# Feed-forward weight prefetch, weight splitting and hidden products moved earlier in the schedule

A Trainium2 kernel in raw Bass, reviewed for correctness before it was run.

## The reference

~~~python
import numpy as np
import jax
import jax.numpy as jnp
def _softmax(x, axis=-1):
    return jax.nn.softmax(x, axis=axis)
def _gelu(x):
    return jax.nn.gelu(x, approximate=True)
def _silu(x):
    return jax.nn.silu(x)
def _sigmoid(x):
    return jax.nn.sigmoid(x)
def _layernorm(x, axis=-1, eps=1e-05):
    m = jnp.mean(x, axis=axis, keepdims=True)
    v = jnp.var(x, axis=axis, keepdims=True)
    return (x - m) / jnp.sqrt(v + eps)
def _scatter_add(tgt, idx, src, axis=0):
    return tgt.at[idx].add(src)
def _segment_sum(src, seg, n):
    return jax.ops.segment_sum(src, seg, n)
kernel_name = 'mk_decoder_postln_d1_seqx_r8_066f24'
def setup_inputs(seed: int=0):
    np.random.seed(seed)
    _w = jnp.asarray
    def _rec_inputs():
        import jax
        import jax.numpy as jnp
        _rk = jax.random.key(seed)
        x = 0.01048 + 0.1018 * jax.random.normal(jax.random.fold_in(_rk, 1), (4, 256, 256), jnp.float32)
        _lenS = 256 - jax.random.randint(jax.random.fold_in(_rk, 7), (4,), 0, max(1, 256 // 4) + 1, jnp.int32)
        _lenS2 = 256 - jax.random.randint(jax.random.fold_in(_rk, 8), (4,), 0, max(1, 256 // 4) + 1, jnp.int32)
        _ctx_512P = jax.random.normal(jax.random.fold_in(_rk, 11), (4, 16, 64), jnp.float32)
        _ctx_512c = jax.random.dirichlet(jax.random.fold_in(_rk, 511), 0.3 * jnp.ones((16,), jnp.float32), (4, 256))
        _ctx_512t = jnp.einsum('bsk,bkd->bsd', _ctx_512c, _ctx_512P)
        _ctx_512t = _ctx_512t * jax.lax.rsqrt(jnp.mean(jnp.square(_ctx_512t)) + 1e-12) * 0.953939
        ctx_512 = -0.000292821 + 1.00034 * (_ctx_512t + 0.3 * jax.random.normal(jax.random.fold_in(_rk, 611), (4, 256, 64), jnp.float32))
        return (x, ctx_512)
    x, ctx_512 = _rec_inputs()
    def _L0_attn_setup():
        import jax, jax.numpy as jnp
        import numpy as np
        EMBED_DIM = 256
        N_HEADS = 16
        HEAD_DIM = EMBED_DIM // N_HEADS
        B, T = (2, 256)
        def rope(x, pos):
            half = HEAD_DIM // 2
            freqs = 10000.0 ** (-jnp.arange(half, dtype=jnp.float32) / half)
            theta = pos[:, None].astype(jnp.float32) * freqs[None, :]
            sin = jnp.sin(theta)[None, None, :, :]
            cos = jnp.cos(theta)[None, None, :, :]
            x1 = x[..., 0::2]
            x2 = x[..., 1::2]
            return jnp.concatenate([x1 * cos - x2 * sin, x1 * sin + x2 * cos], axis=-1)
        key = jax.random.key(seed)
        k1, k2, k3, k4, k5 = jax.random.split(key, 5)
        bound_qkv = 1.0 / np.sqrt(EMBED_DIM)
        return {'x': jax.random.normal(k1, (B, T, EMBED_DIM), dtype=jnp.float32), 'w_qkv': jax.random.uniform(k2, (3 * EMBED_DIM, EMBED_DIM), minval=-bound_qkv, maxval=bound_qkv), 'b_qkv': jax.random.uniform(k3, (3 * EMBED_DIM,), minval=-bound_qkv, maxval=bound_qkv), 'w_out': jax.random.uniform(k4, (EMBED_DIM, EMBED_DIM), minval=-bound_qkv, maxval=bound_qkv), 'b_out': jax.random.uniform(k5, (EMBED_DIM,), minval=-bound_qkv, maxval=bound_qkv)}
    _L0_attn_all = _L0_attn_setup()
    _L0_attn_in = {k: v for k, v in _L0_attn_all.items() if k in ('w_qkv', 'b_qkv', 'w_out', 'b_out')}
    del _L0_attn_all
    def _L0_xattn_setup():
        import jax, jax.numpy as jnp
        import numpy as np
        LRELU_ALPHA = 0.2
        MASK_VAL = -10000000000.0
        B, N, F_IN = (4, 256, 64)
        H, F_OUT = (8, 32)
        F_HID = H * F_OUT
        def gat_layer(x, adj, W, a_self, a_neigh, b):
            feat = jnp.einsum('nf,hfo->hno', x, W)
            attn_self = jnp.einsum('hno,ho->hn', feat, a_self)
            attn_neigh = jnp.einsum('hno,ho->hn', feat, a_neigh)
            e = attn_self[:, :, None] + attn_neigh[:, None, :]
            e = jax.nn.leaky_relu(e, LRELU_ALPHA)
            e = e + MASK_VAL * (1.0 - adj)[None, :, :]
            alpha = jax.nn.softmax(e, axis=-1)
            out = jnp.einsum('hnm,hmo->hno', alpha, feat) + b[:, None, :]
            out = jnp.transpose(out, (1, 0, 2)).reshape(out.shape[1], -1)
            return jax.nn.elu(out)
        key = jax.random.key(seed)
        ks = jax.random.split(key, 10)
        feats = jax.random.normal(ks[0], (B, N, F_IN), dtype=jnp.float32)
        a = (jax.random.uniform(ks[1], (B, N, N)) < 0.01).astype(jnp.float32)
        adj = jnp.maximum(a, jnp.eye(N, dtype=jnp.float32)[None])
        s0 = 1.0 / np.sqrt(F_IN)
        s1 = 1.0 / np.sqrt(F_HID)
        return {'feats': feats, 'adj': adj, 'W0': jax.random.normal(ks[2], (H, F_IN, F_OUT), dtype=jnp.float32) * s0, 'a_self0': jax.random.normal(ks[3], (H, F_OUT), dtype=jnp.float32) * 0.1, 'a_neigh0': jax.random.normal(ks[4], (H, F_OUT), dtype=jnp.float32) * 0.1, 'b0': jnp.zeros((H, F_OUT), dtype=jnp.float32), 'W1': jax.random.normal(ks[5], (H, F_HID, F_OUT), dtype=jnp.float32) * s1, 'a_self1': jax.random.normal(ks[6], (H, F_OUT), dtype=jnp.float32) * 0.1, 'a_neigh1': jax.random.normal(ks[7], (H, F_OUT), dtype=jnp.float32) * 0.1, 'b1': jnp.zeros((H, F_OUT), dtype=jnp.float32)}
    _L0_xattn_all = _L0_xattn_setup()
    _L0_xattn_in = {k: v for k, v in _L0_xattn_all.items() if k in ('W0', 'a_self0', 'a_neigh0', 'b0', 'W1', 'a_self1', 'a_neigh1', 'b1')}
    del _L0_xattn_all
    def _L0_ffn_setup():
        import jax, jax.numpy as jnp
        import numpy as np
        H = 256
        E = 16
        K = 4
        F_E = 176
        F_S = 704
        B, S = (2, 256)
        key = jax.random.key(seed)
        ks = jax.random.split(key, 9)
        sc = 0.02
        return {'hidden_states': jax.random.normal(ks[0], (B, S, H), dtype=jnp.float32), 'gate_w': jax.random.normal(ks[1], (E, H), dtype=jnp.float32) * sc, 'expert_gate_w': jax.random.normal(ks[2], (E, F_E, H), dtype=jnp.float32) * sc, 'expert_up_w': jax.random.normal(ks[3], (E, F_E, H), dtype=jnp.float32) * sc, 'expert_down_w': jax.random.normal(ks[4], (E, H, F_E), dtype=jnp.float32) * sc, 'shared_gate_w': jax.random.normal(ks[5], (F_S, H), dtype=jnp.float32) * sc, 'shared_up_w': jax.random.normal(ks[6], (F_S, H), dtype=jnp.float32) * sc, 'shared_down_w': jax.random.normal(ks[7], (H, F_S), dtype=jnp.float32) * sc, 'shared_expert_gate_w': jax.random.normal(ks[8], (1, H), dtype=jnp.float32) * sc}
    _L0_ffn_all = _L0_ffn_setup()
    _L0_ffn_in = {k: v for k, v in _L0_ffn_all.items() if k in ('gate_w', 'expert_gate_w', 'expert_up_w', 'expert_down_w', 'shared_gate_w', 'shared_up_w', 'shared_down_w', 'shared_expert_gate_w')}
    del _L0_ffn_all
    return {'x': x, 'ctx_512': ctx_512, 'L0_attn_w_qkv': _L0_attn_in['w_qkv'], 'L0_attn_b_qkv': _L0_attn_in['b_qkv'], 'L0_attn_w_out': _L0_attn_in['w_out'], 'L0_attn_b_out': _L0_attn_in['b_out'], 'L0_xattn_W0': _L0_xattn_in['W0'], 'L0_xattn_a_self0': _L0_xattn_in['a_self0'], 'L0_xattn_a_neigh0': _L0_xattn_in['a_neigh0'], 'L0_xattn_b0': _L0_xattn_in['b0'], 'L0_xattn_W1': _L0_xattn_in['W1'], 'L0_xattn_a_self1': _L0_xattn_in['a_self1'], 'L0_xattn_a_neigh1': _L0_xattn_in['a_neigh1'], 'L0_xattn_b1': _L0_xattn_in['b1'], 'L0_ffn_gate_w': _L0_ffn_in['gate_w'], 'L0_ffn_expert_gate_w': _L0_ffn_in['expert_gate_w'], 'L0_ffn_expert_up_w': _L0_ffn_in['expert_up_w'], 'L0_ffn_expert_down_w': _L0_ffn_in['expert_down_w'], 'L0_ffn_shared_gate_w': _L0_ffn_in['shared_gate_w'], 'L0_ffn_shared_up_w': _L0_ffn_in['shared_up_w'], 'L0_ffn_shared_down_w': _L0_ffn_in['shared_down_w'], 'L0_ffn_shared_expert_gate_w': _L0_ffn_in['shared_expert_gate_w']}
def reference(x, ctx_512, L0_attn_w_qkv, L0_attn_b_qkv, L0_attn_w_out, L0_attn_b_out, L0_xattn_W0, L0_xattn_a_self0, L0_xattn_a_neigh0, L0_xattn_b0, L0_xattn_W1, L0_xattn_a_self1, L0_xattn_a_neigh1, L0_xattn_b1, L0_ffn_gate_w, L0_ffn_expert_gate_w, L0_ffn_expert_up_w, L0_ffn_expert_down_w, L0_ffn_shared_gate_w, L0_ffn_shared_up_w, L0_ffn_shared_down_w, L0_ffn_shared_expert_gate_w):
    import jax
    import jax.numpy as jnp
    def _L0_attn_ref(x, w_qkv, b_qkv, w_out, b_out):
        import jax, jax.numpy as jnp
        import numpy as np
        EMBED_DIM = 256
        N_HEADS = 16
        HEAD_DIM = EMBED_DIM // N_HEADS
        B, T = (2, 256)
        def rope(x, pos):
            half = HEAD_DIM // 2
            freqs = 10000.0 ** (-jnp.arange(half, dtype=jnp.float32) / half)
            theta = pos[:, None].astype(jnp.float32) * freqs[None, :]
            sin = jnp.sin(theta)[None, None, :, :]
            cos = jnp.cos(theta)[None, None, :, :]
            x1 = x[..., 0::2]
            x2 = x[..., 1::2]
            return jnp.concatenate([x1 * cos - x2 * sin, x1 * sin + x2 * cos], axis=-1)
        Bn, Tn, D = x.shape
        qkv = x @ w_qkv.T + b_qkv
        q, k, v = jnp.split(qkv, 3, axis=-1)
        def reshape(t):
            return t.reshape(Bn, Tn, N_HEADS, HEAD_DIM).transpose(0, 2, 1, 3)
        q, k, v = map(reshape, (q, k, v))
        pos = jnp.arange(Tn)
        q = rope(q, pos)
        k = rope(k, pos)
        scale = HEAD_DIM ** (-0.5)
        attn = jnp.einsum('bhqd,bhkd->bhqk', q, k) * scale
        causal = jnp.triu(jnp.ones((Tn, Tn), dtype=bool), k=1)
        attn = jnp.where(causal[None, None], -jnp.inf, attn)
        attn = jax.nn.softmax(attn, axis=-1)
        out = jnp.einsum('bhqk,bhkd->bhqd', attn, v)
        out = out.transpose(0, 2, 1, 3).reshape(Bn, Tn, D)
        return out @ w_out.T + b_out
    def _L0_xattn_ref(feats, adj, W0, a_self0, a_neigh0, b0, W1, a_self1, a_neigh1, b1):
        import jax, jax.numpy as jnp
        import numpy as np
        LRELU_ALPHA = 0.2
        MASK_VAL = -10000000000.0
        B, N, F_IN = (4, 256, 64)
        H, F_OUT = (8, 32)
        F_HID = H * F_OUT
        def gat_layer(x, adj, W, a_self, a_neigh, b):
            feat = jnp.einsum('nf,hfo->hno', x, W)
            attn_self = jnp.einsum('hno,ho->hn', feat, a_self)
            attn_neigh = jnp.einsum('hno,ho->hn', feat, a_neigh)
            e = attn_self[:, :, None] + attn_neigh[:, None, :]
            e = jax.nn.leaky_relu(e, LRELU_ALPHA)
            e = e + MASK_VAL * (1.0 - adj)[None, :, :]
            alpha = jax.nn.softmax(e, axis=-1)
            out = jnp.einsum('hnm,hmo->hno', alpha, feat) + b[:, None, :]
            out = jnp.transpose(out, (1, 0, 2)).reshape(out.shape[1], -1)
            return jax.nn.elu(out)
        def per_graph(x, a):
            h = gat_layer(x, a, W0, a_self0, a_neigh0, b0)
            return gat_layer(h, a, W1, a_self1, a_neigh1, b1)
        return jax.vmap(per_graph)(feats, adj)
    def _L0_ffn_ref(hidden_states, gate_w, expert_gate_w, expert_up_w, expert_down_w, shared_gate_w, shared_up_w, shared_down_w, shared_expert_gate_w):
        import jax, jax.numpy as jnp
        import numpy as np
        H = 256
        E = 16
        K = 4
        F_E = 176
        F_S = 704
        B, S = (2, 256)
        b, s, h = hidden_states.shape
        x = hidden_states.reshape(-1, h)
        T = x.shape[0]
        router_logits = x @ gate_w.T
        routing = jax.nn.softmax(router_logits.astype(jnp.float32), axis=-1)
        rw, sel = jax.lax.top_k(routing, K)
        rw = rw / jnp.sum(rw, axis=-1, keepdims=True)
        rw = rw.astype(x.dtype)
        tok = jnp.arange(T)[:, None]
        comb = jnp.zeros((T, E), dtype=x.dtype).at[tok, sel].add(rw)
        def expert_step(acc, wts):
            gw, uw, dw, w = wts
            hdn = jax.nn.silu(x @ gw.T) * (x @ uw.T)
            return (acc + hdn @ dw.T * w[:, None], None)
        out, _ = jax.lax.scan(expert_step, jnp.zeros_like(x), (expert_gate_w, expert_up_w, expert_down_w, comb.T))
        shared = jax.nn.silu(x @ shared_gate_w.T) * (x @ shared_up_w.T) @ shared_down_w.T
        shared = jax.nn.sigmoid(x @ shared_expert_gate_w.T) * shared
        return (out + shared).reshape(b, s, h)
    x = _layernorm(x + _L0_attn_ref(x, L0_attn_w_qkv, L0_attn_b_qkv, L0_attn_w_out, L0_attn_b_out), axis=-1)
    x = _layernorm(x + _L0_xattn_ref(ctx_512, x, L0_xattn_W0, L0_xattn_a_self0, L0_xattn_a_neigh0, L0_xattn_b0, L0_xattn_W1, L0_xattn_a_self1, L0_xattn_a_neigh1, L0_xattn_b1), axis=-1)
    x = _layernorm(x + _L0_ffn_ref(x, L0_ffn_gate_w, L0_ffn_expert_gate_w, L0_ffn_expert_up_w, L0_ffn_expert_down_w, L0_ffn_shared_gate_w, L0_ffn_shared_up_w, L0_ffn_shared_down_w, L0_ffn_shared_expert_gate_w), axis=-1)
    return x
_drawn_inputs = setup_inputs
def setup_inputs(seed=0):
    import zlib
    import numpy as np
    out = dict(_drawn_inputs(seed))
    spreads = {'L0_xattn_b0': (0.0, 0.1), 'L0_xattn_b1': (0.0, 0.1)}
    factors = {'L0_ffn_gate_w': 8.0,
     'L0_ffn_expert_gate_w': 8.0,
     'L0_ffn_expert_up_w': 7.857,
     'L0_ffn_expert_down_w': 7.902,
     'L0_ffn_shared_gate_w': 3.858,
     'L0_ffn_shared_up_w': 3.867,
     'L0_ffn_shared_down_w': 3.877,
     'L0_ffn_shared_expert_gate_w': 8.0}
    for name, (base, spread) in spreads.items():
        noise = np.random.default_rng([zlib.crc32(name.encode()), seed]).standard_normal(out[name].shape)
        drawn = base * np.exp(spread * noise) if base else spread * noise
        out[name] = jnp.asarray(drawn.astype(out[name].dtype))
    for name, factor in factors.items():
        out[name] = (out[name] * factor).astype(out[name].dtype)
    return out
~~~

## The kernel before

This version passed the check below.

Parts that the change does not touch are left out, as marked.

~~~python
import concourse.bass as bass
from concourse import mybir
from contextlib import ExitStack
B, T, D = 4, 256, 256
P = 128
NT = T // P
KD = D // P
NH, DH = 16, 16
SLOT = 64
VS = 32
CF, GH, GO = 64, 8, 32
PTS, ALS, ATS = 8, 5, 8
NE, FE, FS, TOPK = 16, 176, 704, 4
NG = NE + 1
NGP = NG + 1
NF = -(-(NE * FE + FS) // P)
NTT = B * NT
CHUNK = 512
NCH = B * T // CHUNK
EPS = 1e-5
NEG = -1e30
MASK_SCALE = 1e10
CAUSAL = P + T
SMX = 3 * DH + 2
BLOCKS = ((0, 0), (1, 0), (0, 1), (1, 1), (2, 0), (3, 0), (2, 1), (3, 1))
UNITS = 8 * len(BLOCKS)
SLOTS = UNITS + 12
PROJECT_AT = {5: (2, 0), 6: (2, 1), 7: (2, 2), 15: (3, 0), 16: (3, 1), 17: (3, 2)}
ROTATE_AT = {7: (2, 0), 8: (2, 1), 18: (3, 0), 19: (3, 1)}
TURN_AT = {9: 2, 26: 3}
SCORES_AT = {0: (1, 2, 5), 1: (1, 5, 8), 10: (2, 0, 1), 11: (2, 1, 2), 12: (2, 2, 3), 13: (2, 3, 4), 14: (2, 4, 6),
             15: (2, 6, 8), 27: (3, 0, 2), 28: (3, 2, 3), 29: (3, 3, 4), 30: (3, 4, 6), 31: (3, 6, 8)}
MAXIMA_AT = {2: 1, 16: 2, 32: 3}
EXPS_AT = {3: (1, 0, 2), 4: (1, 2, 4), 5: (1, 4, 6), 6: (1, 6, 8), 17: (2, 0, 1), 18: (2, 1, 2), 19: (2, 2, 3),
           20: (2, 3, 4), 21: (2, 4, 6), 22: (2, 6, 8), 33: (3, 0, 2), 34: (3, 2, 3), 35: (3, 3, 4), 36: (3, 4, 6),
           37: (3, 6, 8)}
VALUES_AT = {4: (1, 0, 1), 5: (1, 1, 2), 6: (1, 2, 3), 7: (1, 3, 4), 19: (2, 0, 1), 21: (2, 1, 2), 22: (2, 2, 3),
             23: (2, 3, 4), 34: (3, 0, 1), 36: (3, 1, 2), 37: (3, 2, 3), 38: (3, 3, 4)}
SUMS_AT = {5: (1, 0), 7: (1, 1), 21: (2, 0), 23: (2, 1), 36: (3, 0), 38: (3, 1)}
HEADS_AT = {7: 1, 24: 2, 38: 3}
OUT_AT = {7: 1, 25: 2, 39: 3}
NORM_AT = {7: 1, 26: 2, 39: 3}
XB_AT = {3: 1, 20: 2, 34: 3}
PREPARE_AT = {24: 4, 32: 5}
SPLIT_AT = {49: 0, 53: 1, 57: 2}
TURN_LOGITS_AT = {40: 0, 71: 1}
CENTER_AT = {41: 0, 71: 1}
GATE_EXP_AT = {41: 0, 71: 1}
BEST_AT = {45: 0, 72: 1}
GATES_AT = {46: 0, 73: 1}
TURN_GATES_AT = {48: 0, 74: 1}
def score_bank(i, u):
    if i == 0:
        return u % 2 * 4
    return 6 if i == 1 and u in (0, 2, 4) else 0
def turn_bank(i, n):
    return (0, 1, 4, 5)[n % 4] if i == 0 else n % 2 + (6 if i == 1 else 0)
def project_bank(i, piece):
    return piece if i == 0 else (6, 7, 6)[piece] if i == 1 else 3
AHEAD = 14
FFN_AT = UNITS - 1
LOADS = [(j, (0,)) for j in range(AHEAD)]
for j in range(AHEAD, NF):
    LOADS += [(j, (0, 1))] + ([(j - AHEAD, (1,))] if j < NF - 2 else [])
LOADS += [(AHEAD - 2, (1,)), (AHEAD - 1, (1,))]
FFN = [(w, j, c) for w, (j, cs) in enumerate(LOADS) for c in cs]
LAST = {w: n for n, (w, j, c) in enumerate(FFN)}
WSL, GSL = 3, 4
OUT_STEP = max(n for n, step in enumerate(FFN) if step[2] == 0) + 2
def ffn_bank(n):
    return 6 if n >= 3 and n % 2 else 4
def bank_free(n):
    return n if n < 3 else 0 if n == 3 else n - 1
# ... lines 74 to 76 left out
def gate_loads(n):
    return sum(1 if experts(FFN[k][1])[1] == P else 2 for k in range(n % GSL, n + 1, GSL))
class Steps:
    def __init__(self, eng, sem):
# ... lines 81 to 89 left out
def decoder_layer(nc, xT, x, ctxT, wqkvT, bqkv, woT, bo, W0f, W0r, A0, b0, W1f, W1r, A1, b1,
# ... lines 91 to 93 left out
    ALU = mybir.AluOpType
    ACT = mybir.ActivationFunctionType
    AX = mybir.AxisListType
    ctx = ExitStack()
    with ctx:
        def sb(name, shape, dt=f32):
            return ctx.enter_context(nc.sbuf_tensor(name, shape, dt))
        def sem(name):
            return ctx.enter_context(nc.semaphore(name))
        PS = ctx.enter_context(nc.psum_tensor("PS", [P, 8, 512], f32))
# ... lines 104 to 145 left out
        WC = D + 2 * GH
# ... lines 147 to 186 left out
        gates = nc.dram_tensor("gates", [NG, B * T], f32, kind="Internal").ap()
        WJ = 4 * P + D
        wraw = pT[:, :, :].rearrange("p h q -> p (h q)")[:, 0:WSL * WJ].rearrange("p (s w) -> p s w", s=WSL)
        stats3 = sb("stats3", [P, NTT, 6])
        mv3 = sb("mv3", [P, NTT, 2])
# ... lines 192 to 204 left out
        def routed(half):
            return PS[:, 2, 0:NTT // 2 * NGP].rearrange("p (t g) -> p t g", g=NGP)
        cb = onehot[:, :, :].bitcast(f32).rearrange("p (s a) t -> p s (a t)", s=GSL)
        whi = q3T[:, :, :, :].rearrange("p i a b -> p (i a b)")[:, 0:WSL * WJ].rearrange("p (s w) -> p s w", s=WSL)
        wlo_a = k3T[:, :, :].rearrange("p a b -> p (a b)")[:, 0:2 * WJ].rearrange("p (s w) -> p s w", s=2)
        wlo_b = q3T[:, :, :, :].rearrange("p i a b -> p (i a b)")[:, WSL * WJ:(WSL + 1) * WJ]
        def wlo(slot, cols):
            return wlo_a[:, slot, cols] if slot < 2 else wlo_b[:, cols]
# ... lines 213 to 225 left out
        S = {n: sem(n) for n in names}
# ... lines 227 to 232 left out
        def _(sp):
# ... lines 234 to 239 left out
            def place_maxima(i):
                sp.wait_ge(S["negmT_ready"], i + 1)
                for odd in range(2):
                    for part in range(2):
                        row, first = SLOT * odd + 3 * DH + part, (2 * odd + part) * (NH // 2)
                        sp.dma_start(q3T[row:row + 1, i % 2, :, :].bitcast(f32),
                                     negmT[first:first + NH // 2, :].bitcast(f32)).then_inc(S["negT_loaded"], 16)
            def load_hidden(w):
                if w >= WSL:
                    sp.wait_ge(S["wd_split"], w - WSL + 1)
                sp.dma_start(wraw[:, w % WSL, :], ffnW[LOADS[w][0]]).then_inc(S[f"w_loaded{w % WSL}"], 16)
            def store_gates(half):
                sp.wait_ge(S["combT_ready"], half + 1)
                cols = slice(half * CHUNK, (half + 1) * CHUNK)
                sp.dma_start(gates[:, cols], combT[:, cols]).then_inc(S["gates_stored"], 16)
                sp.wait_ge(S["gates_stored"], 16 * (half + 1))
            def load_gates(n):
                w, j, c = FFN[n]
                if n >= GSL:
                    sp.wait_ge(S["c_used"], n - GSL + 1)
                cols = slice(c * CHUNK, (c + 1) * CHUNK)
                e, first = experts(j)
                done = S[f"cb_loaded{n % GSL}"]
                sp.dma_start(cb[0:first, n % GSL, :], gates[e:e + 1, cols].partition_broadcast(first)).then_inc(done, 16)
                if first < P:
                    sp.dma_start(cb[first:P, n % GSL, :],
                                 gates[e + 1:e + 2, cols].partition_broadcast(P - first)).then_inc(done, 16)
            sp.dma_start(xT_sb[:], xT[0]).then_inc(S["xT_loaded"], 16)
            for dst, src in ((rope_sb[:], rope_cs), (identf[:], ident), (maskq[:], causal_q)):
                sp.dma_start(dst, src).then_inc(S["tables_loaded"], 16)
            for dst, src in ((stage_n, node_onehot), (reset_sb[:], scan_reset)):
                sp.dma_start(dst, src).then_inc(S["consts_loaded"], 16)
            for b in range(B):
                sp.dma_start(ctx_sb[:, b, :], ctxT[b]).then_inc(S["ctx_loaded"], 16)
            sp.dma_start(xres[:], x[0]).then_inc(S["xres_loaded"], 16)
            for dst, src in ((w1r_sb[:], W1r), (a1_sb[:], A1), (w1c[:, :, 0:D], W1f)):
                sp.dma_start(dst, src).then_inc(S["gat_w_loaded"], 16)
            load_x(1, 3)
            place_maxima(0)
            load_x(2, 6)
            load_residual(1)
            place_maxima(1)
            load_residual(2)
            load_x(3, 9)
            place_maxima(2)
            load_residual(3)
            place_maxima(3)
            sp.wait_ge(S["pv_done"], 4 * B)
            for w in range(WSL):
                load_hidden(w)
            store_gates(0)
            sp.wait_ge(S["z_ready"], UNITS)
            for n in range(GSL):
                load_gates(n)
            for n in range(GSL, len(FFN)):
                w = FFN[n - GSL][0]
                if LAST[w] == n - GSL and w + WSL < len(LOADS):
                    load_hidden(w + WSL)
                if n == AHEAD + 1:
                    store_gates(1)
                load_gates(n)
            for t in range(NTT):
                sp.wait_ge(S["out_ready"], t + 1)
                sp.dma_start(out[t], y3[:, t, :]).then_inc(S["out_stored"], 16)
            sp.wait_ge(S["out_stored"], 16 * NTT)
        @block.gpsimd
        def _(pool):
            def padding(a):
                return a[:, :, :].bitcast(f32).rearrange("p t (h s) -> p t h s", s=SLOT)
            pool.memset(mhalf[:], -0.5).then_inc(S["setup_zero"], 1)
            pool.memset(onehot[:].bitcast(f32), 0.0).then_inc(S["spread_zero"], 1)
            pool.memset(nsT[:].bitcast(f32), 0.0).then_inc(S["spread_zero"], 1)
            pool.memset(padding(q3)[:, :, :, 3 * DH:SLOT], 0.0).then_inc(S["setup_zero"], 1)
            pool.memset(padding(k3)[:, :, :, 3 * DH:SMX], 1.0).then_inc(S["setup_zero"], 1)
            pool.memset(padding(k3)[:, :, :, SMX:SLOT], 0.0).then_inc(S["setup_zero"], 1)
            vflat = vaug[:, :, :, :, :].rearrange("p a t h v -> p (a t h) v")
            pool.memset(vflat[:, :, DH:DH + 1], 1.0).then_inc(S["setup_zero"], 1)
            pool.memset(vflat[:, :, DH + 1:VS], 0.0).then_inc(S["setup_zero"], 1)
            pool.wait_ge(S["tables_loaded"], 16 * 3)
            pool.tensor_copy(identb[:], identf[:]).then_inc(S["identb_ready"], 1)
            pool.wait_ge(S["setup_zero"], 6)
            def sines(i, t):
                pool.wait_ge(S["qk_biased"], NT * i + t + 1)
                table = rope_sb[:, t, 1, :].unsqueeze(1).broadcast_to([P, 2 * NH, DH])
                pool.tensor_tensor(t2[:, t, :].rearrange("p (h d) -> p h d", d=DH),
                                   qk[:, t, :].rearrange("p (h d) -> p h d", d=DH),
                                   table, ALU.mult).then_inc(S["t2_ready"], 1)
            def split_keys(i, t):
                pool.wait_ge(S["rot_ready"], NT * i + t + 1)
                kv = k3[:, t, :].rearrange("p (h s) -> p h s", s=SLOT)
                src = rot[:, t, NH:2 * NH, :]
                pool.tensor_copy(kv[:, :, 0:DH], src).then_inc(S["k3_hi"], 1)
                pool.tensor_copy(kv[:, :, DH:2 * DH], src)
                pool.wait_ge(S["k3_hi"], NT * i + t + 1)
                pool.tensor_tensor(kv[:, :, 2 * DH:3 * DH], src, kv[:, :, 0:DH].bitcast(f32),
                                   ALU.subtract).then_inc(S["k3_ready"], 1)
            def split_graph_weights():
                pool.wait_ge(S["fold_copied"], 1)
                pool.wait_ge(S["gat_w_loaded"], 16 * 8)
                pool.wait_ge(S["router_w_loaded"], 16)
                pool.tensor_copy(w0h[:], w0c[:]).then_inc(S["gat_hi"], 1)
                pool.tensor_copy(w1h[:], w1c[:]).then_inc(S["gat_hi"], 1)
                pool.tensor_copy(bh[:], b01).then_inc(S["gat_hi"], 1)
                pool.tensor_copy(gw_hi[:], gw_sb[:]).then_inc(S["gat_hi"], 1)
                pool.wait_ge(S["gat_hi"], 4)
# ... lines 345 to 357 left out
                                   channel_multiplier=-1).then_inc(S["masked"], 1)
            def inverse_deviation(n):
                pool.wait_ge(S["var_ready"], n + 1)
                pool.tensor_tensor(rstd[:], vareps[:], mhalf[:, 0:NT], ALU.pow).then_inc(S["rstd_ready"], 1)
            chain = Steps(pool, S["pool_step"])
            def split_part(cols, w, done):
                slot = w % WSL
                if w >= WSL:
                    pool.tensor_tensor(idle_p[:], mhalf[:, 0:1], mhalf[:, 0:1], ALU.mult)
                chain.link(pool.tensor_copy(whi[:, slot, cols], wraw[:, slot, cols]))
                pool.tensor_tensor(wlo(slot, cols), wraw[:, slot, cols], whi[:, slot, cols].bitcast(f32),
                                   ALU.subtract).then_inc(S[done], 1)
            def split_gate_up(w):
                pool.wait_ge(S[f"w_loaded{w % WSL}"], 16 * (w // WSL + 1))
                if w >= WSL:
                    pool.wait_ge(S["u_ready"], LAST[w - WSL] + 1)
                split_part(slice(0, 4 * P), w, "w_split")
            def split_down(w):
                if w >= WSL:
                    pool.wait_ge(S["down_done"], LAST[w - WSL] + 1)
                split_part(slice(4 * P, WJ), w, "wd_split")
            sines(0, 0)
            sines(0, 1)
            split_keys(0, 0)
            split_keys(0, 1)
            pool.wait_ge(S["ctx_loaded"], 16 * B)
            pool.tensor_copy(ctx_hi, ctx_sb).then_inc(S["ctx_split"], 1)
            pool.wait_ge(S["ctx_split"], 1)
            pool.tensor_tensor(ctx_lo, ctx_sb, ctx_hi.bitcast(f32), ALU.subtract).then_inc(S["ctx_split"], 1)
            split_graph_weights()
            pool.wait_ge(S["att_w_loaded"], 48)
            add_output_bias(0)
            sines(1, 0)
            sines(1, 1)
            for a in range(6):
                mask_pair(0, a)
            split_keys(1, 0)
            for a in range(6, 8):
                mask_pair(0, a)
            split_keys(1, 1)
            inverse_deviation(0)
            normed = 1
            for n in range(SLOTS):
                if n in EXPS_AT:
                    i, first, end = EXPS_AT[n]
                    for a in range(first, end):
                        mask_pair(i, a)
                if n in XB_AT:
                    add_output_bias(XB_AT[n])
                if n in NORM_AT:
                    inverse_deviation(normed)
                    normed += 1
                if n in ROTATE_AT:
                    sines(*ROTATE_AT[n])
                if n - 1 in ROTATE_AT:
                    split_keys(*ROTATE_AT[n - 1])
                if n % 8 == 3 and 11 <= n < UNITS + 8 and BLOCKS[n // 8 - 1][1] == 1:
                    inverse_deviation(normed)
                    normed += 1
                if n in SPLIT_AT:
                    pool.wait_ge(S["st_ready"], 8 * B)
                    pool.wait_ge(S["pv_done"], 4 * B)
                    pool.wait_ge(S["z_ready"], n)
                    split_gate_up(SPLIT_AT[n])
                    split_down(SPLIT_AT[n])
                if n > FFN_AT + 2:
                    w = n - FFN_AT - 3 + WSL
                    split_gate_up(w)
                    if w > WSL:
                        split_down(w - 1)
            for w in range(SLOTS - FFN_AT - 3 + WSL, len(LOADS)):
                split_gate_up(w)
                split_down(w - 1)
            split_down(len(LOADS) - 1)
            for c in range(NCH):
                tiles = slice(4 * c, 4 * c + 4)
                pool.wait_ge(S["var3_ready"], c + 1)
                pool.tensor_tensor(rstd3[:, tiles], ve3[:, tiles], mhalf[:, tiles],
                                   ALU.pow).then_inc(S["rstd3_ready"], 1)
        @block.scalar
        def _(act):
            act.dma_start(wqkv_sb[:], wqkvT).then_inc(S["wqkv_loaded"], 16)
            for dst, src in ((bqkv_sb[:], bqkv.partition_broadcast(P)), (wo_sb[:], woT),
                             (bo_sb[:], bo.partition_broadcast(P))):
                act.dma_start(dst, src).then_inc(S["att_w_loaded"], 16)
            for dst, src in ((w0r_sb[:], W0r), (a0_sb[:], A0), (w0c[:, 0:D], W0f),
                             (b01[:, 0, :], b0), (b01[:, 1, :], b1)):
                act.dma_start(dst, src).then_inc(S["gat_w_loaded"], 16)
            act.dma_start(gw_sb[:], gwT).then_inc(S["router_w_loaded"], 16)
            act.wait_ge(S["consts_loaded"], 16 * 2)
            act.wait_ge(S["spread_zero"], 1)
            for t in range(NT):
                act.activation(onehot[0:2 * GH, :, t * P:(t + 1) * P], stage_n, ACT.Copy).then_inc(S["sel_ready"], 1)
            def turned_qk(i, n):
                act.wait_ge(S["qkT_ps"], 8 * i + n + 1)
                t, half, which = n // 4, n % 2, (n % 4) // 2
                cols = slice(t * P, (t + 1) * P)
                if which == 0:
                    dst = q3T[:, i % 2, 4 * half:4 * half + 4, cols].rearrange("p (k c) n -> p k c n", c=2)
                else:
                    dst = keys_turned(i, half)[:, :, :, cols]
                act.activation(dst, PS[:, turn_bank(i, n), :].rearrange("p (k c n) -> p k c n", c=2, n=P),
                               ACT.Copy).then_inc(S["qkT_ready"], 1)
            def numerators(i, a):
                act.wait_ge(S["st_ready"], 8 * i + a + 1)
                if a >= 4:
                    act.wait_ge(S["pv_done"], 4 * i + (a - 4) // 2 + 1)
                elif i:
                    act.wait_ge(S["pv_done"], 4 * (i - 1) + 2 + a // 2 + 1)
                base = 0 if i else a % 2 * 4
                act.activation(pT[:, 2 * a % PTS:2 * a % PTS + 2, :], PS[:, base:base + 2, 0:CAUSAL], ACT.Exp,
                               scale=DH ** -0.5).then_inc(S["exp_done"], 1)
            def attention_sums(i, half):
                act.wait_ge(S["pv_done"], 4 * i + 2 * half + 2)
# ... lines 472 to 538 left out
            for n in range(6, 8):
                turned_qk(1, n)
            for n in range(SLOTS):
                if n in TURN_AT:
                    for piece in range(8):
                        turned_qk(TURN_AT[n], piece)
                if n in EXPS_AT:
                    i, first, end = EXPS_AT[n]
                    numerators(i, first)
                if n % 8 == 3 and 11 <= n < UNITS + 8:
                    elu_exp(n // 8 - 1)
                if n in SUMS_AT and SUMS_AT[n][1]:
                    attention_sums(*SUMS_AT[n])
                if n < UNITS:
# ... lines 553 to 555 left out
                if n in EXPS_AT:
                    for a in range(first + 1, end):
                        numerators(i, a)
                if n in SUMS_AT and not SUMS_AT[n][1]:
                    attention_sums(*SUMS_AT[n])
                if n in HEADS_AT:
                    attention_out(HEADS_AT[n])
                if n % 8 == 6 and 14 <= n < UNITS + 8:
                    g, layer = BLOCKS[n // 8 - 1]
                    if layer == 0:
                        features(n // 8 + 1)
                    else:
                        copy_logits(g)
                if n % 8 == 1 and 9 <= n < UNITS + 8:
                    feature_sums(n // 8 - 1)
                if n - 1 in PREPARE_AT:
                    features(PREPARE_AT[n - 1])
                if n in GATE_EXP_AT:
                    gate_exps(GATE_EXP_AT[n])
                if n > FFN_AT:
                    round_hidden(n - FFN_AT - 1)
                if n >= FFN_AT:
                    silu(n - FFN_AT)
            for n in range(SLOTS - FFN_AT, len(FFN)):
                round_hidden(n - 1)
                silu(n)
            round_hidden(len(FFN) - 1)
        @block.tensor
        def _(pe):
# ... lines 585 to 604 left out
            def project(i, piece):
                if piece == 0:
# ... lines 607 to 609 left out
                    else:
                        pe.wait_ge(S["feat_ready"], i)
                elif piece == 1 and i > 1:
                    pe.wait_ge(S["qk_biased"], NT * i + 1)
                elif piece == 2:
# ... lines 615 to 619 left out
            def turn_qk(i, first=0, end=8):
                deep = 2 if i else 4
                for n in range(first, end):
# ... lines 623 to 625 left out
                    if n >= deep:
                        pe.wait_ge(S["qkT_ready"], 8 * i + n - deep + 1)
                    elif n == 0 and i == 1:
                        pe.wait_ge(S["v_ready"], 2)
                    elif n == 0 and i:
                        pe.wait_ge(S["y_used"], i)
                    elif n == 0:
# ... lines 633 to 638 left out
            def scores(i, u):
                base = score_bank(i, u)
                if u == 0:
                    pe.wait_ge(S["qkT_ready"], 8 * (i + 1))
                elif i == 1 and u == 1:
                    pe.wait_ge(S["y_used"], 1)
                elif i == 1 and u < 5:
                    pe.wait_ge(S["smax_done"], 8 + u - 1)
                elif i == 1 and u == 5:
                    pe.wait_ge(S["smax_done"], 8 + 4)
                elif i:
# ... lines 650 to 689 left out
            def weigh_values(i, q):
                pe.wait_ge(S["masked"], 8 * i + 2 * q + 2)
                if q == 0:
                    pe.wait_ge(S["v_ready"], i + 1)
                if q == 0 and i:
                    pe.wait_ge(S["oT_ready"], i)
                if q == 2:
# ... lines 697 to 737 left out
            def node_scores(b):
                terms = node_terms(b)
                for t in range(NT):
                    for n, (a, w) in enumerate(terms):
                        mm = pe.matmul(PS[:, 3, t * 2 * GH:(t + 1) * 2 * GH], a(t), w(slice(D, WC)), start=(n == 0),
                                       stop=(n == len(terms) - 1), skip_group_check=True)
                mm.then_inc(S["sc_ps"], 1)
            def turn_node_scores(b):
# ... lines 746 to 752 left out
            def node_features(b):
# ... lines 754 to 756 left out
                for t in range(NT):
                    for n, (a, w) in enumerate(terms):
                        mm = pe.matmul(PS[:, 3, t * D:(t + 1) * D], a(t), w(slice(0, D)), start=(n == 0),
                                       stop=(n == len(terms) - 1), skip_group_check=True)
                        if n == 0:
                            for part in (bh, bl):
# ... lines 763 to 851 left out
            def gate_up(n):
                w, j, c = FFN[n]
                slot = w % WSL
                pe.wait_ge(S["w_split"], w + 1)
                if n == 0:
                    pe.wait_ge(S["lr_done"], UNITS)
                elif n == 3:
                    pe.wait_ge(S["aT_ready"], UNITS)
                    pe.wait_ge(S["gacc_copied"], len(BLOCKS))
                for which, used, ready in ((0, "silu_done", "g_ready"), (1, "u_used", "u_ready")):
                    bank = ffn_bank(n) + which
# ... lines 863 to 872 left out
            def down(n):
                w, j, c = FFN[n]
                slot, cols = w % WSL, slice(4 * P, WJ)
                first = n == 0 if c == 0 else n == AHEAD + 1
                last = n == OUT_STEP - 2 if c == 0 else n == len(FFN) - 1
                pe.wait_ge(S["hid_ready"], n + 1)
                pe.wait_ge(S["wd_split"], w + 1)
                if first:
                    pe.wait_ge(S["combT_ready"], c + 1)
                for t in range(CHUNK // P):
                    bank, out_cols = 2 * c + t // 2, slice((t % 2) * D, (t % 2 + 1) * D)
                    for s, (a, wd) in enumerate(((hid_hi, whi[:, slot, cols]), (hid_lo, whi[:, slot, cols]),
                                                 (hid_hi, wlo(slot, cols)))):
                        mm = pe.matmul(PS[:, bank, out_cols], a[:, n % 2, t * P:(t + 1) * P], wd,
                                       start=(first and s == 0 and t % 2 == 0), stop=(last and s == 2),
                                       skip_group_check=True)
                mm.then_inc(S["down_done"], 1)
# ... lines 890 to 936 left out
            scores(1, 1)
            for n in range(SLOTS):
                if 0 < n <= UNITS:
                    turn_alpha(n - 1)
# ... lines 941 to 955 left out
                if n in MAXIMA_AT:
                    turn_maxima(MAXIMA_AT[n])
                if n % 8 == 2 and 10 <= n < UNITS + 8:
                    turn_features(n // 8 - 1)
                if n in PREPARE_AT:
# ... lines 961 to 966 left out
                if n - 1 in PREPARE_AT:
                    turn_node_scores(PREPARE_AT[n - 1])
                if n % 4 == 1 and 5 <= n <= UNITS + 1:
                    weigh_features((n - 5) // 4)
                if n in EXPS_AT:
                    for a in range(first + 1, end):
                        scoresT(i, a)
                if n % 8 == 4 and 12 <= n < UNITS + 8:
                    turn_layer_out(n // 8 - 1)
                if n % 8 == 5 and 13 <= n < UNITS + 8:
                    b = n // 8 - 1
                    if BLOCKS[b][1]:
                        router_logits(b)
                    else:
                        pe.wait_ge(S["ghT_ready"], b + 1)
                        node_scores(b + 2)
                        turn_node_scores(b + 2)
                if n % 8 == 6 and 14 <= n < UNITS + 8 and BLOCKS[n // 8 - 1][1] == 0:
                    node_features(n // 8 + 1)
                if n - 1 in PREPARE_AT:
# ... lines 987 to 996 left out
                if n in TURN_GATES_AT:
                    turn_gates(TURN_GATES_AT[n])
                if n >= FFN_AT:
                    gate_up(n - FFN_AT)
                if n > FFN_AT + 1:
                    down(n - FFN_AT - 2)
            for n in range(SLOTS - FFN_AT, len(FFN)):
                gate_up(n)
                down(n - 2)
            down(len(FFN) - 2)
            down(len(FFN) - 1)
        @block.vector
        def _(dve):
# ... lines 1010 to 1201 left out
            def turned_gates(half):
                dve.wait_ge(S["combT_ps"], half + 1)
                dve.tensor_copy(combT[:, half * CHUNK:(half + 1) * CHUNK], PS[0:NG, 1 + half, :]).then_inc(S["combT_ready"], 1)
            def hidden(n):
                buf, loaded = n % 2, S[f"cb_loaded{n % GSL}"]
                dve.wait_ge(S["silu_done"], n + 1)
                dve.wait_ge(S["u_ready"], n + 1)
                dve.tensor_tensor(hu[:, buf, :], PS[:, ffn_bank(n) + 1, :], sg[:, buf, :], ALU.mult).then_inc(S["u_used"], 1)
                dve.wait_ge(S["u_used"], n + 1)
                dve.wait_ge(loaded, 16 * gate_loads(n))
                dve.tensor_tensor(hid[:, buf, :], cb[:, n % GSL, :], hu[:, buf, :], ALU.mult).then_inc(S["c_used"], 1)
                if n >= 2:
                    dve.wait_ge(S["down_done"], n - 1)
# ... lines 1215 to 1227 left out
                chain.wait()
                for t in tiles:
                    chain.mark(dve.bn_aggr(mv3[:, t, :], stats3[:, t, :]))
                chain.wait()
                dve.tensor_scalar(ve3[:, 4 * c:4 * c + 4], mv3[:, 4 * c:4 * c + 4, 1], EPS, None,
                                  ALU.add).then_inc(S["var3_ready"], 1)
            def normed_output(c):
                dve.wait_ge(S["rstd3_ready"], c + 1)
                for t in range(4 * c, 4 * c + 4):
                    dve.tensor_scalar(y3[:, t, :], res3[:, t, :], mv3[:, t, 0:1], rstd3[:, t:t + 1],
                                      ALU.subtract, ALU.mult).then_inc(S["out_ready"], 1)
            dve.wait_ge(S["setup_zero"], 6)
            dve.wait_ge(S["att_w_loaded"], 48)
            dve.wait_ge(S["tables_loaded"], 16 * 3)
            add_bias(0, 0)
            rotate(0, 0)
            add_bias(0, 1)
            rotate(0, 1)
            add_bias(0, 2)
            fold_weights()
            for u in range(8):
                row_maxima(0, u)
            split_maxima(0)
            add_bias(1, 0)
            turned_maxima(0)
            add_bias(1, 1)
            split_scores(0)
            add_bias(1, 2)
            turned_scores(0)
            rotate(1, 0)
            rotate(1, 1)
            split_scores(1)
            turned_scores(1)
            attention_over_sums(0)
            first_residual(0)
            dve.wait_ge(S["consts_loaded"], 16 * 2)
            dve.wait_ge(S["sel_ready"], 2)
            dve.wait_ge(S["ctx_split"], 2)
            mask(0, 0)
            mask_and_min(0)
            row_maxima(1, 0)
            count = 1
            for n in range(SLOTS):
                late = OUT_AT.get(n) and OUT_AT.get(n) == NORM_AT.get(n)
                if n + 1 < UNITS and not late:
                    mask_and_min(n + 1)
                if n == 0:
                    row_maxima(1, 1)
                if n in NORM_AT and OUT_AT.get(n) != NORM_AT[n]:
                    mask(NORM_AT[n], count)
                    count += 1
                if n % 8 == 4 and 12 <= n < UNITS + 8 and BLOCKS[n // 8 - 1][1]:
                    g = BLOCKS[n // 8 - 1][0]
                    normed(count, resid2, x2[:, NT * g:NT * (g + 1), :]).then_inc(S["gh_ready"], 1)
                    count += 1
                if 0 < n <= UNITS:
                    turned_alpha(n - 1)
                if n in SCORES_AT:
                    i, first, end = SCORES_AT[n]
                    for u in range(first, end):
                        row_maxima(i, u)
                    if end == 8:
                        split_maxima(i)
                if n in MAXIMA_AT:
                    turned_maxima(MAXIMA_AT[n])
                if n % 8 == 2 and 10 <= n < UNITS + 8:
                    divide(n // 8 - 1)
                if n in PREPARE_AT:
                    split_scores(PREPARE_AT[n])
                if n - 1 in PREPARE_AT:
                    turned_scores(PREPARE_AT[n - 1])
                if n % 8 == 3 and 11 <= n < UNITS + 8:
                    layer_out(n // 8 - 1)
                if n % 8 == 4 and 12 <= n < UNITS + 8:
                    turned_layer_out(n // 8 - 1)
                if n % 8 == 5 and 13 <= n < UNITS + 8 and BLOCKS[n // 8 - 1][1] == 0:
                    split_scores(n // 8 + 1)
                    turned_scores(n // 8 + 1)
                if n in PROJECT_AT:
                    add_bias(*PROJECT_AT[n])
                if n in HEADS_AT:
                    attention_over_sums(HEADS_AT[n])
                if n in OUT_AT:
                    first_residual(OUT_AT[n])
                if late:
                    mask(NORM_AT[n], count)
                    count += 1
                    mask_and_min(n + 1)
                if n in ROTATE_AT:
                    rotate(*ROTATE_AT[n])
                if n in CENTER_AT:
                    center_logits(CENTER_AT[n])
                if n > FFN_AT:
                    hidden(n - FFN_AT - 1)
                if n in BEST_AT:
                    best_experts(BEST_AT[n])
                if n in GATES_AT:
                    share_gates(GATES_AT[n])
                if n in TURN_GATES_AT:
                    turned_gates(TURN_GATES_AT[n])
            for n in range(SLOTS - FFN_AT - 1, len(FFN)):
                hidden(n)
                if n == OUT_STEP:
                    output_moments(0)
                if n == OUT_STEP + 1:
                    normed_output(0)
            dve.wait_ge(S["gh_ready"], len(BLOCKS))
            output_moments(1)
            normed_output(1)
def layouts(np, a):
    c = np.ascontiguousarray
    def rows(w):
        return c(w.reshape(-1, P, w.shape[-1]).transpose(1, 0, 2))
    x, con = a["x"], a["ctx_512"]
    out = {
        "xT": c(x.transpose(0, 2, 1).reshape(B, KD, P, T).transpose(0, 2, 1, 3)),
        "x": c(x.reshape(B, NT, P, D).transpose(0, 2, 1, 3)),
        "ctxT": c(con.transpose(0, 2, 1)),
        "wqkvT": rows(a["L0_attn_w_qkv"].T),
        "bqkv": a["L0_attn_b_qkv"],
        "woT": rows(a["L0_attn_w_out"].T),
        "bo": a["L0_attn_b_out"],
    }
    for n in range(2):
        w = a[f"L0_xattn_W{n}"]
        fold = np.zeros((GH, GO, 2 * GH), np.float32)
        for h in range(GH):
            fold[h, :, h] = a[f"L0_xattn_a_self{n}"][h]
            fold[h, :, GH + h] = a[f"L0_xattn_a_neigh{n}"][h]
        flat = w.transpose(1, 0, 2).reshape(w.shape[1], D)
        out[f"W{n}f"] = c(flat) if n == 0 else rows(flat)
        out[f"W{n}r"] = rows(flat.T)
        out[f"A{n}"] = rows(fold.reshape(D, 2 * GH))
        out[f"b{n}"] = c(a[f"L0_xattn_b{n}"].reshape(1, D))
    router = np.zeros((D, NGP), np.float32)
    router[:, 0:NE] = a["L0_ffn_gate_w"].T
    router[:, NE] = a["L0_ffn_shared_expert_gate_w"][0]
    out["gwT"] = rows(router)
    hidden = NF * P
    wide = []
    for kind in ("gate", "up"):
        w = np.zeros((hidden, D), np.float32)
        w[0:NE * FE] = a[f"L0_ffn_expert_{kind}_w"].reshape(NE * FE, D)
        w[NE * FE:NE * FE + FS] = a[f"L0_ffn_shared_{kind}_w"]
        wide.append(w.reshape(NF, P, KD, P).transpose(0, 3, 2, 1).reshape(NF, P, KD * P))
    w = np.zeros((hidden, D), np.float32)
    w[0:NE * FE] = a["L0_ffn_expert_down_w"].transpose(0, 2, 1).reshape(NE * FE, D)
    w[NE * FE:NE * FE + FS] = a["L0_ffn_shared_down_w"].T
# ... lines 1376 to 1408 left out
_ORDER = ["xT", "x", "ctxT", "wqkvT", "bqkv", "woT", "bo", "W0f", "W0r", "A0", "b0", "W1f", "W1r", "A1", "b1",
          "gwT", "ffnW", "rope_cs", "causal_q", "causal_k", "ident", "head_sel", "node_onehot", "gate_sel",
          "scan_reset"]
def kernel(**inputs):
# ... lines 1413 to 1420 left out
    for name in _ORDER:
        a = np.ascontiguousarray(arrays[name])
        sent[f"in_{name}"] = a
        args.append(nc.dram_tensor(f"in_{name}", a.shape, mybir.dt.from_np(a.dtype), kind="ExternalInput").ap())
    out = nc.dram_tensor("out_0", (NTT, P, D), mybir.dt.float32, kind="ExternalOutput").ap()
# ... lines 1426 to 1429 left out
~~~

## The change

The change runs the feed-forward weight pipeline further ahead of the matmuls. The sync queue issues loads 3 to 5 as soon as their staging slots are free, then stays two rounds of three slots ahead of the steps that use them. From block 3 on, GpSimd splits each weight block of the slot loop two slots sooner and at the top of the slot. The Vector engine also forms the hidden product at the top of the slot, so PSUM banks and gate buffers are freed before the remaining graph and routing work.

~~~diff
--- before.py
+++ after.py
@@ -287,18 +287,20 @@
             sp.wait_ge(S["pv_done"], 4 * B)
             for w in range(WSL):
                 load_hidden(w)
             store_gates(0)
+            for w in range(WSL, 2 * WSL):
+                load_hidden(w)
             sp.wait_ge(S["z_ready"], UNITS)
             for n in range(GSL):
                 load_gates(n)
             for n in range(GSL, len(FFN)):
                 w = FFN[n - GSL][0]
-                if LAST[w] == n - GSL and w + WSL < len(LOADS):
-                    load_hidden(w + WSL)
                 if n == AHEAD + 1:
                     store_gates(1)
                 load_gates(n)
+                if LAST[w] == n - GSL and w + 2 * WSL < len(LOADS):
+                    load_hidden(w + 2 * WSL)
             for t in range(NTT):
                 sp.wait_ge(S["out_ready"], t + 1)
                 sp.dma_start(out[t], y3[:, t, :]).then_inc(S["out_stored"], 16)
             sp.wait_ge(S["out_stored"], 16 * NTT)
@@ -397,8 +399,13 @@
             split_keys(1, 1)
             inverse_deviation(0)
             normed = 1
             for n in range(SLOTS):
+                if n > FFN_AT:
+                    w = n - FFN_AT - 1 + WSL
+                    split_gate_up(w)
+                    if w > WSL:
+                        split_down(w - 1)
                 if n in EXPS_AT:
                     i, first, end = EXPS_AT[n]
                     for a in range(first, end):
                         mask_pair(i, a)
@@ -419,14 +426,9 @@
                     pool.wait_ge(S["pv_done"], 4 * B)
                     pool.wait_ge(S["z_ready"], n)
                     split_gate_up(SPLIT_AT[n])
                     split_down(SPLIT_AT[n])
-                if n > FFN_AT + 2:
-                    w = n - FFN_AT - 3 + WSL
-                    split_gate_up(w)
-                    if w > WSL:
-                        split_down(w - 1)
-            for w in range(SLOTS - FFN_AT - 3 + WSL, len(LOADS)):
+            for w in range(SLOTS - FFN_AT - 1 + WSL, len(LOADS)):
                 split_gate_up(w)
                 split_down(w - 1)
             split_down(len(LOADS) - 1)
             for c in range(NCH):
@@ -1267,8 +1269,10 @@
             mask_and_min(0)
             row_maxima(1, 0)
             count = 1
             for n in range(SLOTS):
+                if n > FFN_AT:
+                    hidden(n - FFN_AT - 1)
                 late = OUT_AT.get(n) and OUT_AT.get(n) == NORM_AT.get(n)
                 if n + 1 < UNITS and not late:
                     mask_and_min(n + 1)
                 if n == 0:
@@ -1316,10 +1320,8 @@
                 if n in ROTATE_AT:
                     rotate(*ROTATE_AT[n])
                 if n in CENTER_AT:
                     center_logits(CENTER_AT[n])
-                if n > FFN_AT:
-                    hidden(n - FFN_AT - 1)
                 if n in BEST_AT:
                     best_experts(BEST_AT[n])
                 if n in GATES_AT:
                     share_gates(GATES_AT[n])
~~~

## The check

The check is the build for the chip, then a run in the instruction-level simulator with its race detector on. The run must end, and the outputs must be finite and agree with the reference within bounds. The ways it can end:

A. it passes
B. a data race: two accesses to the same memory (SBUF, PSUM or DRAM) that nothing orders, a PSUM bank conflict among them
C. a semaphore race: a wait that different increments can meet, or an increment or clear that is not ordered with a wait and can change what the wait sees
D. deadlock or hang: instructions wait on each other for ever, whether the build finds the cycle, the simulator stops, or the run times out
E. NaN or inf turns up in an output or on the way
F. wrong values: finite, but they differ from the reference by more than the check allows
G. a read of memory that was never written or still holds another tile's data, or an access out of bounds
H. the build refuses the kernel: no space, an operand or instruction that the hardware rules do not allow, or a check of the builder such as low-precision accumulation
I. the chip stops the program with an error

## The review, before the run

Sizes: `UNITS` = 64, `SLOTS` = 76, `FFN_AT` = 63, `NF` = 28. That gives 42 loads and 56 steps.

**Sync queue, safe.** Loads 3–5 wait for `wd_split` 1, 2 and 3, which Pool gives in slots 49, 53 and 57, all before `z_ready` 64. In the loop, load w+6 is issued at n = `LAST[w]` + 4. `LAST[35]` = 46 and n − 4 reaches 51, so loads 6–41 are each issued once. The staging slot is reused only after `S["wd_split"], w - WSL + 1`. The `w_loaded` target 16·(w//3+1) still matches one load in flight per semaphore. `store_gates(1)` now precedes load 17, which is first needed at step 19.

**Pool, safe.** Slot n runs `split_gate_up(n-61)`, which needs `gate_up(n-64)` from PE slot n−1. It also runs `split_down(n-62)`, which needs `down(n-65)` from PE slot n. The consumers are PE slots n+2 and n+3. Slot 75 ends with w = 14 and the tail starts at 15, so no block is skipped or split twice. `inverse_deviation` in slot 67 now sits behind `down(2)`. That depends on `hidden(2)`, not on anything after slot 67.

**Overwrites, safe.** `whi`/`wlo` slots still wait for `u_ready` and `down_done` of the old block. `cb` still waits for `c_used`. PSUM banks still follow `silu_done` and `u_used`. The Trainium skill's PSUM page requires ordering by bank and quadrant, and those waits are unchanged. Values, shapes and dtypes do not change.

**Vector order, slots 64–70, safe.** `hidden(0)` needs `gate_up(0)` and `silu(0)` from slot 63. `hidden(3)` needs `gate_up(3)`, which waits for `aT_ready` 64 and `gacc_copied` 8. `turned_alpha(63)` and `divide(7)` are in Vector slots 64 and 66, ahead of it. On Scalar, `elu_exp(7)` in slot 67 should need only Vector slot 66. The slot-70 `copy_logits` needs Vector slot 68 through PE slot 69.

**Least trusted: slot 71.** `hidden(n)` has to do more than the two products shown. `down` reads both `hid_hi` and `hid_lo`. Scalar's `round_hidden(n)` supplies the rounded part, and no visible Pool code makes the remainder. After `dve.wait_ge(S["down_done"], n - 1)`, the hidden tail of the function should therefore wait for `round_hidden(n)` and subtract.

Scalar's slot 71 runs in this order:
- `gate_exps(GATE_EXP_AT[n])`, half 1
- `round_hidden(n - FFN_AT - 1)`, which is `round_hidden(7)`
- `silu(8)`

`gate_exps(1)` takes the exponent of the centred logits, so it must wait for Vector's `center_logits(1)`. `CENTER_AT` puts that in slot 71 as well.

The old Vector order was `center_logits(1)`, then `hidden(7)`, and the chain closed. The new order puts `hidden(7)` at the top of slot 71, with `center_logits(1)` behind it:
- Vector waits in `hidden(7)` for Scalar's `round_hidden(7)`.
- Scalar reaches that only after `gate_exps(1)`.
- `gate_exps(1)` waits for `center_logits(1)`.
- `center_logits(1)` is queued behind `hidden(7)` on Vector.

Each engine's program runs in order, so neither side can move. PE then stalls at `down(7)`, Pool and sync follow, and no output is stored. Half 0 is safe because its slot 41 precedes the feed-forward steps. The cycle needs no unusual timing, so the run should stop there every time.

The remaining doubt is that the tail of `hidden` and the body of `gate_exps` are not shown. If either lacks its wait, the schedule drains. An SBUF alias exposed by the earlier `hidden` writes is a smaller possibility.

Chances: A 8%, B 3%, C 1%, D 85%, E 0.5%, F 1%, G 1%, H 0.5%, I 0%.

Forecast: D

## The result

The version deadlocked.

~~~text
DeadlockException: Deadlock detected!
simulate(): machine quiescent with 13 timeline(s) still parked — deadlock:
  core 0 I-154: parked on SemWait { wait: SyncWait { sync_type: semaphore, id: 186, ant_name: Some("wd_split"), wait_mode: sem_ge_imm, wait_value: Some(11), wait_reg: None }, receive_overhead_ns: 0 }
  core 0 I-1661: parked on SemWait { wait: SyncWait { sync_type: semaphore, id: 172, ant_name: Some("gate_centered"), wait_mode: sem_ge_imm, wait_value: Some(2), wait_reg: None }, receive_overhead_ns: 8 }
  core 0 I-1662: parked on DeviceAcquire { device: Engine { engine: Activation, component: WAIT_STAGE }, role: OTHER, parts: DeviceParts { mask: 65535, mode: 0 } }
  core 0 I-1664: parked on DeviceAcquire { device: Engine { engine: Activation, component: WAIT_STAGE }, role: OTHER, parts: DeviceParts { mask: 65535, mode: 0 } }
  core 0 I-4301: parked on SemWait { wait: SyncWait { sync_type: semaphore, id: 194, ant_name: Some("hid_ready"), wait_mode: sem_ge_imm, wait_value: Some(8), wait_reg: None }, receive_overhead_ns: 12 }
  core 0 I-634: parked on SemWait { wait: SyncWait { sync_type: semaphore, id: 195, ant_name: Some("down_done"), wait_mode: sem_ge_imm, wait_value: Some(8), wait_reg: None }, receive_overhead_ns: 35 }
  core 0 I-635: parked on DeviceAcquire { device: Engine { engine: Pool, component: WAIT_STAGE }, role: OTHER, parts: DeviceParts { mask: 65535, mode: 0 } }
  core 0 I-637: parked on DeviceAcquire { device: Engine { engine: Pool, component: WAIT_STAGE }, role: OTHER, parts: DeviceParts { mask: 65535, mode: 0 } }
  core 0 I-639: parked on DeviceAcquire { device: Engine { engine: Pool, component: WAIT_STAGE }, role: OTHER, parts: DeviceParts { mask: 65535, mode: 0 } }
  core 0 I-6857: parked on SemWait { wait: SyncWait { sync_type: semaphore, id: 193, ant_name: Some("hid_rounded"), wait_mode: sem_ge_imm, wait_value: Some(8), wait_reg: None }, receive_overhead_ns: 7 }
  core 0 I-6859: parked on DeviceAcquire { device: Engine { engine: DVE, component: WAIT_STAGE }, role: OTHER, parts: DeviceParts { mask: 65535, mode: 0 } }
  core 0 I-6861: parked on DeviceAcquire { device: Engine { engine: DVE, component: WAIT_STAGE }, role: OTHER, parts: DeviceParts { mask: 65535, mode: 0 } }
  core 0 I-6863: parked on DeviceAcquire { device: Engine { engine: DVE, component: WAIT_STAGE }, role: OTHER, parts: DeviceParts { mask: 65535, mode: 0 } }
  Core 0: DVE waits for ACT, ACT waits for DVE.
[cut]
~~~

## The repair

A later version passed the same check. Against the failing version:

~~~diff
--- before.py
+++ after.py
@@ -39,19 +39,19 @@
 SUMS_AT = {5: (1, 0), 7: (1, 1), 21: (2, 0), 23: (2, 1), 36: (3, 0), 38: (3, 1)}
 HEADS_AT = {7: 1, 24: 2, 38: 3}
 OUT_AT = {7: 1, 25: 2, 39: 3}
 NORM_AT = {7: 1, 26: 2, 39: 3}
 XB_AT = {3: 1, 20: 2, 34: 3}
 PREPARE_AT = {24: 4, 32: 5}
 SPLIT_AT = {49: 0, 53: 1, 57: 2}
 TURN_LOGITS_AT = {40: 0, 71: 1}
 CENTER_AT = {41: 0, 71: 1}
-GATE_EXP_AT = {41: 0, 71: 1}
+GATE_EXP_AT = {41: 0, 72: 1}
 BEST_AT = {45: 0, 72: 1}
 GATES_AT = {46: 0, 73: 1}
 TURN_GATES_AT = {48: 0, 74: 1}
 def score_bank(i, u):
     if i == 0:
         return u % 2 * 4
     return 6 if i == 1 and u in (0, 2, 4) else 0
 def turn_bank(i, n):
     return (0, 1, 4, 5)[n % 4] if i == 0 else n % 2 + (6 if i == 1 else 0)
~~~

## Why

The cause is the pair of Vector hunks, which move `hidden(n - FFN_AT - 1)` from below `center_logits(CENTER_AT[n])` to the top of the slot. It fails in slot 71, where 71 − 63 − 1 = 7, so the call is `hidden(7)`. `CENTER_AT = {41: 0, 71: 1}` puts `center_logits(1)` in the same slot.

**Order in the two streams.**
- Scalar, slot 71: `gate_exps(1)`, then `round_hidden(7)`, then `silu(8)`. The change did not touch this.
- Vector, slot 71, before: `center_logits(1)`, then `hidden(7)`.
- Vector, slot 71, after: `hidden(7)`, then `center_logits(1)`.

**The cycle.** Scalar waits in `gate_exps(1)`, and the message shows that wait as `gate_centered` at 2. The second increment should come from `center_logits(1)`, which on Vector now stands behind `hidden(7)`. Vector waits inside `hidden(7)`; the message shows `hid_rounded` at 8, the eighth rounding (n = 0 to 7). That is `round_hidden(7)`, which on Scalar stands behind `gate_exps(1)`. Each awaited call is queued behind its own engine's waiting call. The tool says the same: "DVE waits for ACT, ACT waits for DVE."

In the old order `center_logits(1)` ran before Vector needed any rounding for step 7, so Scalar could pass `gate_exps(1)` and reach `round_hidden(7)`. Half 0 never had the problem. Its slot is 41, and `hidden` starts only when `n > FFN_AT`, that is at slot 64.

**The other waits follow from this one.**
- The tensor engine waits for `hid_ready` at 8: `down(7)` waits for n + 1 = 8, which finishing `hidden(7)` should supply.
- Pool waits for `down_done` at 8. The first 14 loads have one step each, so `LAST[7]` is 7. `split_down(10)` therefore waits for 7 + 1 = 8, which `down(7)` gives.
- The remaining semaphore wait, `wd_split` at 11, fits `load_hidden(13)` on the sync queue (13 − 3 + 1). The eleventh increment is `split_down(10)`.
- The `DeviceAcquire` entries name the wait stages of Activation, Pool and DVE, each of which also has an instruction held at a semaphore.

**The repair.** It changes one entry, `GATE_EXP_AT = {41: 0, 72: 1}`. Scalar's slot 71 now begins its feed-forward work with `round_hidden(7)`, so Vector finishes `hidden(7)` and goes on to `center_logits(1)`. In slot 72 Scalar runs `gate_exps(1)`, whose wait is met from Vector's slot 71. `round_hidden(8)` comes next, in time for `hidden(8)` at the top of Vector's slot 72. `best_experts(1)` comes after `hidden(8)` in that slot, so it can still use the exponents. The cycle is gone because the program order changed; no wait was dropped, so this is a cure.

The sync and Pool hunks have nothing to do with the fault. They stay in the repaired version, and so does the Vector move. Moving `hidden` back below `center_logits` would also break this cycle (with the new Pool and sync order: not run).

**Not settled.** The bodies of `gate_exps`, `round_hidden` and `center_logits` and the tail of `hidden` are left out. Which call raises `gate_centered` and `hid_rounded` is read from names, counts and order. No timing is shown, so whether the new schedule is faster is open.

## On a chip

It would hang on a chip too, since the cycle lies in the program order of the Scalar and Vector streams and does not depend on timing. This rests on the code, on the tool message and on the Trainium skill's page "Trainium Architecture — The Big Picture", by which each engine has its own instruction stream and engines synchronize only through semaphores. No chip run is shown.

## The review in hindsight

The review found the fault and chose the right letter. The deciding step was to write out both engines' programs for slot 71 and compare them: "The new order puts `hidden(7)` at the top of slot 71, with `center_logits(1)` behind it". It set that beside Scalar's unchanged order of `gate_exps`, `round_hidden`, `silu`.

It had to infer two waits in left-out lines. The visible `down` reads both `hid_hi` and `hid_lo`, which led it to a wait for `round_hidden` inside `hidden`. That `gate_exps(1)` takes the exponent of the centred logits led it to a wait for them, and `CENTER_AT` showed that `center_logits(1)` is in slot 71 as well. It marked both as doubts, and the message confirmed them as `hid_rounded` at 8 and `gate_centered` at 2.

Its prediction that "PE then stalls at `down(7)`, Pool and sync follow" matches the parked waits. Its finding that the sync and Pool hunks are safe agrees with the repaired version, which keeps them and passes. No flaw in it shows in the runs printed here.

## What to carry to other kernels

When a call moves within one engine's slot, list everything it now precedes there. For each of those, find which other engine waits for it and what stands behind that wait. A call that depends on another engine halfway through holds its engine at that wait, so moving it earlier can delay everything it passes. Check above all the slots where a one-time step coincides with the steady loop, such as the 71 shared by `CENTER_AT` and `GATE_EXP_AT` here: the same move had no effect on half 0 in slot 41.
